# A change to a kernel

A Trainium2 kernel in raw Bass. Each change is traced through the code before it is run; then its result is given, and at the end why.

## The inputs

From the reference program:

~~~python
kernel_name = 'mk_adj_preln_d4_adj_r2_3b94be'
~~~

The reference program's inputs, by name, type and shape:

~~~text
x: float32 [8, 1024, 128]
adj: int32 [1024, 1024]
L0_gnn_Ws: float32 [128, 64]
L0_gnn_Wt: float32 [128, 64]
L0_gnn_Wc: float32 [128, 128]
L1_gnn_Wq: float32 [128, 128]
L1_gnn_Wk: float32 [128, 128]
L1_gnn_Wv: float32 [128, 128]
L1_gnn_Wo: float32 [128, 128]
L1_gnn_bo: float32 [128]
L2_gnn_W: float32 [128, 128]
L2_gnn_a: float32 [256, 1]
L2_gnn_node_weights: float32 [1024]
L2_gnn_node_bias: float32 [1024]
L2_gnn_ln_gamma: float32 [128]
L2_gnn_ln_beta: float32 [128]
L3_gnn_W: float32 [128, 128]
L3_gnn_a: float32 [256, 1]
~~~

## The kernel

This version passes the check below. Parts that the changes do not touch are left out, as marked.

~~~python
from contextlib import ExitStack
import numpy as np
import concourse.bass as bass
from concourse import mybir
from concourse.alu_op_type import AluOpType as ALU
ACT = mybir.ActivationFunctionType
F32, F16, BF16, I32 = mybir.dt.float32, mybir.dt.float16, mybir.dt.bfloat16, mybir.dt.int32
P = 128
B = 8
N = 1024
D = 128
T = N // P
HALF = 512
BIG = 1.0e30
EPS = 1e-5
SPLIT = 64.0
VSCALE = 256.0
SHIFT = 1024.0
PBIAS = float(12 * np.log(2.0))
ALPHA = 0.2
def build(nc, x, adj, adj_t, w_st, w_c, w_q, w_k, w_v, w_o, b_o, w_2, a_2, nw, nb, gamma, beta, w_3, w_3t, a_3, out):
    with ExitStack() as ctx:
        x_sb = ctx.enter_context(nc.sbuf_tensor("x_sb", [P, B * T, D], F32))
        mask_a = ctx.enter_context(nc.sbuf_tensor("mask_a", [P, T, N], BF16))
        mask_t = ctx.enter_context(nc.sbuf_tensor("mask_t", [P, T, N], BF16))
        ident_f = ctx.enter_context(nc.sbuf_tensor("ident_f", [P, P], F32))
        ident_b = ctx.enter_context(nc.sbuf_tensor("ident_b", [P, P], BF16))
        ident_h = ctx.enter_context(nc.sbuf_tensor("ident_h", [P, P], F16))
        shared = dict(x_sb=x_sb, mask_a=mask_a, mask_t=mask_t, ident_f=ident_f, ident_b=ident_b, ident_h=ident_h)
        set_up(nc, x, adj, adj_t, **shared)
        score_layer(nc, Score("L0", heads=1, maps=2, work_banks=1, rot=2, pool=(3,)),
                    dict(qk=[w_st], v=w_c), **shared)
        score_layer(nc, Score("L1", heads=4, maps=4, work_banks=2, rot=4, pool=(1, 4, 7)),
                    dict(qk=[w_q, w_k], v=w_v, o=w_o, b=b_o), **shared)
        gat_layer(nc, Gat("L2", gated=True), dict(v=w_2, s=a_2, gate=nw, shift=nb, gamma=gamma, beta=beta), **shared)
        gat_layer(nc, Gat("L3", gated=False), dict(v=w_3, vt=w_3t, s=a_3), **shared)
        finish(nc, x_sb, out)
def set_up(nc, x, adj, adj_t, x_sb, mask_a, mask_t, ident_f, ident_b, ident_h):
    RING = 4
    with ExitStack() as ctx:
        ring = ctx.enter_context(nc.sbuf_tensor("adj_ring", [P, RING, N], I32))
        x_in = ctx.enter_context(nc.semaphore("x_in"))
        adj_in = [ctx.enter_context(nc.semaphore(f"adj_in{r}")) for r in range(RING)]
        masked = ctx.enter_context(nc.semaphore("masked"))
        blank = ctx.enter_context(nc.semaphore("blank"))
        block = ctx.enter_context(nc.Block())
        @block.sync
        def _(sp):
            for k in range(2 * T):
                if k >= RING:
                    sp.wait_ge(masked, k - RING + 1)
                src = (adj, adj_t)[k // T]
                nc.sync.dma_start(ring[:, k % RING], src[(k % T) * P:(k % T + 1) * P, :]).then_inc(adj_in[k % RING], 16)
        @block.scalar
        def _(act):
            for b in range(B):
                nc.scalar.dma_start(x_sb[:, b * T:(b + 1) * T], x[b].rearrange("(t p) d -> p t d", p=P)).then_inc(x_in, 16)
            act.wait_ge(x_in, 16 * B)
        @block.vector
        def _(dve):
            for k in range(2 * T):
                dve.wait_ge(adj_in[k % RING], 16 * (k // RING + 1))
                nc.vector.tensor_scalar((mask_a, mask_t)[k // T][:, k % T], ring[:, k % RING], 0.0, -BIG,
                                        ALU.is_le, ALU.mult).then_inc(masked, 1)
        @block.gpsimd
        def _(pool):
            for ident in (ident_f, ident_b, ident_h):
                nc.gpsimd.memset(ident[:], 0.0).then_inc(blank, 1)
            for k, ident in enumerate((ident_f, ident_b, ident_h)):
                pool.wait_ge(blank, k + 1)
                nc.gpsimd.affine_select(out=ident[:], in_=ident[:], compare_op=ALU.not_equal, fill=1.0,
                                        base=0, pattern=[[-1, P]], channel_multiplier=1)
class Score:
    def __init__(self, name, heads, maps, work_banks, rot, pool):
        self.name, self.heads, self.maps, self.work_banks, self.rot, self.pool = name, heads, maps, work_banks, rot, pool
        self.batches = maps // heads
        self.iters = B // self.batches
        self.steps = T * maps
        self.dh = D // heads
        self.multi = heads > 1
        self.mrow = 96 if self.multi else 64
        self.projections = 4 if self.multi else 2
        self.vw = 2 * self.dh + 1
        self.aw = self.vw if self.multi else self.dh + 1
        self.acc_per_bank = 4 if self.multi else 3
        self.acc_banks = -(-T // self.acc_per_bank)
        self.root_lag = 2 if self.multi else 1
        self.pre = list(range(-(rot + 24) if self.multi else -(rot + 14), 0))
    def norm_at(self, part, s, later=0):
        if self.multi:
            return 0 if part == "pre" and s == self.pre[0] + later else 1 if part == "body" and s == 1 + later else None
        m, t = divmod(s - later + self.rot + 14, T)
        return m if t == 0 and m >= 0 and (part != "last" or m < self.maps) else None
    def work(self, part, s):
        prologue = [("T", 0), ("T", 1)] + [("QK", k) for k in range(self.projections)] + [("V", 0), ("V", 1)]
        got = []
        if self.multi:
            if part == "pre" and s - self.pre[0] < 10:
                j = s - self.pre[0] - 2
                return [(kind, 0, k) for kind, k in prologue[j:j + 1]] if j >= 0 else []
            m, t = divmod(s + self.rot + 12, T)
            if t == 0:
                got += [("M", m - 1, 0), ("M", m - 1, 1)]
            got += [("S1", m, 2 * t), ("S1", m, 2 * t + 1)]
            got = [g for g in got if g[1] >= 0 and (part != "last" or g[1] < self.maps)]
            if part == "body" and 4 <= s < 12:
                got.append((prologue[s - 4][0], 1, prologue[s - 4][1]))
            if part != "pre":
                got = {29: [("OT", 0, 0)], 30: [("OT", 0, 1)], 31: [("WO", 0, 0), ("WO", 0, 1)]}.get(s, []) + got
            return got
        m, t = divmod(s + self.rot + 8, T)
        first, count = [(0, 1), (1, 2), (3, 1), (4, 2), (6, 1), (7, 1), (8, 0), (8, 0)][t]
        if t == 6:
            got += [("M", m, 0), ("M", m, 1)]
        for k in range(first, first + count):
            got += [("S1", m, 2 * k), ("S1", m, 2 * k + 1)]
        m, t = divmod(s + self.rot + 13, T)
        first, count = {0: (0, 2), 1: (2, 2), 3: (4, 1), 4: (5, 1)}.get(t, (0, 0))
        got += [(kind, m, k) for kind, k in prologue[first:first + count]]
        return [g for g in got if g[1] >= 0 and (part != "last" or g[1] < self.maps)]
    def uses(self, part):
        steps = self.pre if part == "pre" else range(self.steps)
        return [g for s in steps for g in self.work(part, s)]
def rsqrt_steps(pool, nc, mean_var, rvar, guess, rstd, root_s, done, var_ready, tick):
    NEWTON = 4
    WAITS = 3 + 4 * NEWTON - 1
    tmp = guess[:].bitcast(F32)
    def inverse_root(b):
        k = [b * WAITS]
        def step(instruction):
            instruction.then_inc(root_s, 1)
# ... lines 132 to 148 left out
def score_layer(nc, sc, w, x_sb, mask_a, mask_t, ident_f, ident_b, ident_h):
    NS, S, L, dh, multi = sc.maps, sc.steps, sc.name, sc.dh, sc.multi
    PLACES = 4
    EXP_SCALE = 1.0 / SPLIT ** 2 / (float(np.sqrt(dh)) if multi else 1.0)
    KH = sc.projections + 2
    N_QK = len(w["qk"])
    N_ST = 1 if multi else 2
    S1_ROWS = [96] if multi else [128, 64]
    S2_ROWS = [97] if multi else [128, 65]
    USES = {part: sc.uses(part) for part in ("pre", "body", "last")}
    N_PRE, N_BODY = len(USES["pre"]), len(USES["body"])
    assert N_BODY % sc.work_banks == 0
    with ExitStack() as ctx:
        def sb(name, shape, dt):
            return ctx.enter_context(nc.sbuf_tensor(f"{L}_{name}", shape, dt))
        def ps(name, shape, dt=F32):
            return ctx.enter_context(nc.psum_tensor(f"{L}_{name}", shape, dt))
        def sem(name):
            return ctx.enter_context(nc.semaphore(f"{L}_{name}"))
# ... lines 168 to 179 left out
        stage_lo = [sb(f"stage_lo{k}", [P, N], F16) for k in range(N_QK)]
        stage_v = sb("stage_v", [P, sc.heads, T, sc.vw], F16)
        st_q = [[sb(f"st_q{m}_{k}", [P, N], F16) for k in range(N_ST)] for m in range(NS)]
        st_k = [[sb(f"st_k{m}_{k}", [P, N], F16) for k in range(N_ST)] for m in range(NS)]
# ... lines 184 to 236 left out
        plo_pool = sem("plo_pool")
        av_done = sem("av_done")
        acc_lo = sem_multi("acc_lo")
        ep_s = sem("ep_s")
        acc_free = sem("acc_free")
        o_ready = sem_multi("o_ready")
        xb_ready = sem_multi("xb_ready")
        def map_no(i, m):
            return i * NS + m
        def batch_no(i, m):
            return i * sc.batches + m // sc.heads
        def wait_released(eng, i, kind, m, k):
            if kind == "T":
                eng.wait_ge(h_ready, 2 * (i * sc.batches + m) + k + 1)
            elif kind == "QK":
                eng.wait_ge(qk_ready, sc.projections * (i * sc.batches + m) + k + 1)
            elif kind == "V":
                eng.wait_ge(v_ready, 2 * (i * sc.batches + m) + k + 1)
            elif kind == "S1":
                eng.wait_ge(s1_done, 2 * T * map_no(i, m) + k + 1)
            elif kind == "M":
                eng.wait_ge(m_row, 2 * map_no(i, m) + k + 1)
            elif kind == "OT":
                eng.wait_ge(ot_ready, 2 * i + k + 1)
            elif kind == "WO":
                eng.wait_ge(x_done, 2 * i + k + 1)
        def use_no(part, i, n):
            return n if part == "pre" else N_PRE + i * N_BODY + n
        def bank_of(part, n):
            return (n if part == "pre" else N_PRE + n) % sc.work_banks
        def pooled(t):
            return sum(a <= t for a in sc.pool)
        def wait_low(eng, i, u):
            m, t = divmod(u, T)
            if t in sc.pool:
                eng.wait_ge(plo_pool, map_no(i, m) * pooled(T - 1) + pooled(t))
            else:
                eng.wait_ge(plo_dve, map_no(i, m) * (T - pooled(T - 1)) + t + 1 - pooled(t))
        def parts(eng, body):
            body("pre", 0, sc.pre)
            with eng.Fori(0, sc.iters - 1) as i:
                body("body", i, range(S))
            body("last", sc.iters - 1, range(S))
        def has(part, u):
            return u >= 0 and (part != "last" or u < S)
        block = ctx.enter_context(nc.Block())
        @block.sync
        def _(sp):
            for dst, src in [*zip(w_qk, w["qk"]), (w_v, w["v"])] + ([(w_o, w["o"]), (b_o, w["b"])] if multi else []):
                sp.dma_start(dst[:], src).then_inc(w_in, 16)
            sp.wait_ge(ready, 1)
            def fill_stack(i, m):
                slot, h = m % NS, m % sc.heads
                sp.wait_ge(qk_ready, sc.projections * batch_no(i, m) + sc.projections)
                if multi:
                    rows = slice(h * dh, (h + 1) * dh)
                    moves = [(st_q[slot][0], stage_hi[0], rows, 0), (st_q[slot][0], stage_hi[0], rows, dh),
                             (st_q[slot][0], stage_lo[0], rows, 2 * dh), (st_k[slot][0], stage_hi[1], rows, 0),
                             (st_k[slot][0], stage_lo[1], rows, dh), (st_k[slot][0], stage_hi[1], rows, 2 * dh)]
                else:
                    q, k = slice(0, 64), slice(64, 128)
                    moves = [(st_q[slot][0], stage_hi[0], q, 0), (st_q[slot][0], stage_lo[0], q, 64),
                             (st_k[slot][0], stage_hi[0], k, 0), (st_k[slot][0], stage_hi[0], k, 64),
                             (st_q[slot][1], stage_hi[0], q, 0), (st_k[slot][1], stage_lo[0], k, 0)]
                for dst, src, rows, at in moves:
                    sp.dma_start(dst[at:at + rows.stop - rows.start, :], src[rows, :]).then_inc(st_in[slot], 16)
            def fill_values(i, m):
                sp.wait_ge(v_ready, 2 * batch_no(i, m) + 2)
                sp.dma_start(v_sl[m % NS][:], stage_v[:, m % sc.heads]).then_inc(v_in[m % NS], 16)
            def body(part, i, steps):
                for s in steps:
                    if multi and part == "pre" and s == steps[0]:
                        for m in range(NS):
                            fill_stack(i, m)
                            fill_values(i, m)
                    elif multi and part == "body" and s in (13, 14, 21, 28):
                        m = (13, 14, 21, 28).index(s)
                        sp.wait_ge(av_done, (map_no(i, m) + 1) * T)
                        fill_stack(i, NS + m)
                        fill_values(i, NS + m)
                    elif not multi:
                        m, t = divmod(s + sc.rot + 10, T)
                        if t == 0 and m >= 0 and (part != "last" or m < NS):
                            if m >= NS:
                                sp.wait_ge(s2_full, map_no(i, m - 1) * T)
                            fill_stack(i, m)
                        m, t = divmod(s + sc.rot + 8, T)
                        if t == 0 and m >= 0 and (part != "last" or m < NS):
                            if m >= NS:
                                sp.wait_ge(av_done, map_no(i, m - 1) * T)
                            fill_values(i, m)
            parts(sp, body)
        @block.tensor
        def _(pe):
            pe.wait_ge(ready, 2)
            def take_bank(part, i, n):
                uses, back = USES[part], n - sc.work_banks
                if back >= 0:
                    wait_released(pe, i, *uses[back])
                elif part != "pre":
                    wait_released(pe, 0, *USES["pre"][N_PRE + back])
                    wait_released(pe, i - 1, *USES["body"][N_BODY + back])
                return wk[:, bank_of(part, n)]
            def work(part, i, n, kind, m, k):
                bank = take_bank(part, i, n)
                if kind == "T":
                    pe.wait_ge(ln_ready, T * (i * sc.batches + m) + 4 * k + 4)
                    for t in range(4):
                        last = pe.transpose(bank[:, t * P:(t + 1) * P], hn[:, 4 * k + t], ident_f[:])
                elif kind == "QK":
                    pe.wait_ge(h_ready, 2 * (i * sc.batches + m) + 2)
                    last = pe.matmul(bank, w_qk[k // 2][:], h_t[:, k % 2 * HALF:(k % 2 + 1) * HALF], start=True,
                                     stop=True)
                elif kind == "V":
                    for t in range(4):
                        last = pe.matmul(bank[:, t * P:(t + 1) * P], h_t[:, (4 * k + t) * P:(4 * k + t + 1) * P], w_v[:],
                                         start=(t == 0), stop=(t == 3), skip_group_check=True)
                elif kind == "S1":
                    slot, t, half = m % NS, k // 2, k % 2
                    if k == 0:
                        pe.wait_ge(st_in[slot], (i + m // NS + 1) * 6 * 16)
                    for j, r in enumerate(S1_ROWS):
                        last = pe.matmul(bank, st_q[slot][j][0:r, t * P:(t + 1) * P],
                                         st_k[slot][j][0:r, half * HALF:(half + 1) * HALF],
                                         start=(j == 0), stop=(j == N_ST - 1))
                elif kind == "M":
                    pe.wait_ge(m_col, map_no(i, m) + 1)
                    for t in range(4):
                        last = pe.matmul(bank[sc.mrow:sc.mrow + 1, t * P:(t + 1) * P],
                                         mneg[:, m % NS, 4 * k + t:4 * k + t + 1], ident_h[:], start=(t == 0),
                                         stop=(t == 3), skip_group_check=True)
                elif kind == "OT":
                    pe.wait_ge(o_ready, map_no(i, NS))
                    for t in range(4):
                        last = pe.transpose(bank[:, t * P:(t + 1) * P], o[:, 4 * k + t], ident_f[:])
                elif kind == "WO":
                    pe.wait_ge(ot_ready, 2 * i + k + 1)
                    for t in range(4):
                        last = pe.matmul(bank[:, t * P:(t + 1) * P], o_t[:, (4 * k + t) * P:(4 * k + t + 1) * P], w_o[:],
                                         start=(t == 0), stop=(t == 3), skip_group_check=True)
                last.then_inc(wk_full, 1)
            def values(part, i, u):
                m, t = divmod(u, T)
                slot = m % NS
                if t == 0:
                    pe.wait_ge(v_in[slot], (i + m // NS + 1) * 16)
                    pe.wait_ge(acc_free, map_no(i, m) + 1)
                pe.wait_ge(phi_done, i * S + u + 1)
                wait_low(pe, i, u)
                v = v_sl[slot]
                for n in range(T):
                    hi = p_hi[:, u % PLACES, n * P:(n + 1) * P]
                    lo = p_lo[:, u % PLACES, n * P:(n + 1) * P]
                    first = t == 0 and n % sc.acc_per_bank == 0
                    pe.matmul(acc_tile(n, 0, sc.aw), hi, v[:, t, 0:sc.aw], start=first, stop=False,
                              skip_group_check=True)
                    if not multi:
                        pe.matmul(acc_tile(n, 0, dh), hi, v[:, t, dh + 1:], start=False, stop=False,
                                  skip_group_check=True)
                    last = pe.matmul(acc_tile(n, 0, dh + 1), lo, v[:, t, 0:dh + 1], start=False, stop=(t == T - 1),
                                     skip_group_check=True)
                last.then_inc(av_done, 1)
            def scores(part, i, u):
                m, t = divmod(u, T)
                slot = m % NS
                if u >= 2:
                    pe.wait_ge(phi_done, i * S + u - 1)
                if t == 0:
                    pe.wait_ge(m_row, 2 * map_no(i, m) + 2)
                for half in range(2):
                    cols = slice(half * HALF, (half + 1) * HALF)
                    pe.matmul(s2[:, u % 2, cols], ident_b[:], mask_t[:, t, cols], start=True, stop=False)
                    for j, r in enumerate(S2_ROWS):
                        last = pe.matmul(s2[:, u % 2, cols], st_k[slot][j][0:r, t * P:(t + 1) * P],
                                         st_q[slot][j][0:r, cols], start=False, stop=(j == N_ST - 1))
                last.then_inc(s2_full, 1)
            def body(part, i, steps):
                n = 0
                for s in steps:
                    for kind, m, k in sc.work(part, s):
                        work(part, i, n, kind, m, k)
                        n += 1
                    if has(part, s + sc.rot):
                        values(part, i, s + sc.rot)
                    if has(part, s + sc.rot + 2):
                        scores(part, i, s + sc.rot + 2)
            parts(pe, body)
        @block.scalar
        def _(act):
            act.wait_ge(ready, 1)
            def work(part, i, n, kind, m, k):
                bank = wk[:, bank_of(part, n)]
                act.wait_ge(wk_full, use_no(part, i, n) + 1)
                b = i * sc.batches + m
                if kind == "T":
                    act.activation(h_t[:, k * HALF:(k + 1) * HALF], bank, ACT.Relu).then_inc(h_ready, 1)
                elif kind == "OT":
                    act.activation(o_t[:, k * HALF:(k + 1) * HALF], bank, ACT.Copy).then_inc(ot_ready, 1)
                elif kind == "QK":
                    if k == 0 and not (part == "pre" and m == 0):
                        for slot in (range(NS) if multi else [(m - 1) % NS]):
                            act.wait_ge(st_in[slot], (i + 1 if multi else i + (m - 1) // NS + 1) * 6 * 16)
                    act.activation(stage_hi[k // 2][:, k % 2 * HALF:(k % 2 + 1) * HALF], bank, ACT.Copy)\
                       .then_inc(hi_done, 1)
                elif kind == "V":
                    if k == 0 and not (part == "pre" and m == 0):
                        for slot in (range(NS) if multi else [(m - 1) % NS]):
                            act.wait_ge(v_in[slot], (i + 1 if multi else i + (m - 1) // NS + 1) * 16)
                    act.activation(stage_v[:, :, 4 * k:4 * k + 4, 0:dh].rearrange("p h t d -> p t h d"),
                                   bank.rearrange("p (t h d) -> p t h d", t=4, h=sc.heads), ACT.Copy)\
                       .then_inc(hi_done, 1)
            def probabilities(part, i, u):
                act.wait_ge(s2_full, i * S + u + 1)
                if u >= PLACES:
                    wait_low(act, i, u - PLACES)
                act.activation(p32[:, u % PLACES], s2[:, u % 2], ACT.Exp, bias=pbias[:], scale=EXP_SCALE)\
                   .then_inc(p32_done, 1)
                act.activation(p_hi[:, u % PLACES], s2[:, u % 2], ACT.Exp, bias=pbias[:], scale=EXP_SCALE)\
                   .then_inc(phi_done, 1)
            def low_columns(i, m):
                act.wait_ge(av_done, (map_no(i, m) + 1) * T)
                act.wait_ge(acc_free, map_no(i, m) + 1)
                for bank in range(sc.acc_banks):
                    src, tiles = acc_cols(bank, dh + 1, sc.aw)
                    act.activation(lo_sum[:, tiles], src, ACT.Copy).then_inc(acc_lo, 1)
            def body(part, i, steps):
                n = 0
                for s in steps:
                    for kind, m, k in sc.work(part, s):
                        if kind in ("T", "QK", "V", "OT"):
                            work(part, i, n, kind, m, k)
                        n += 1
                    u = s + sc.rot
                    if multi and has(part, u) and u % T == T - 1:
                        low_columns(i, u // T)
                    if has(part, u + 2):
                        probabilities(part, i, u + 2)
            parts(act, body)
        @block.vector
        def _(dve):
            dve.memset(pbias[:], PBIAS).then_inc(acc_free, 1)
            for m in range(NS):
                dve.memset(st_k[m][-1][sc.mrow:sc.mrow + 1, :], SHIFT)
            dve.memset(stage_v[:, :, :, dh], VSCALE).then_inc(ready, 1)
            dve.wait_ge(w_in, 16 * (N_QK + 1 + 2 * multi))
            for t in w_qk:
                dve.tensor_scalar(t[:], t[:], SPLIT, None, ALU.mult)
            dve.tensor_scalar(w_v[:], w_v[:], VSCALE, None, ALU.mult).then_inc(ready, 1)
            def norm_stats(i, m):
# ... lines 486 to 495 left out
            def norm_rows(i, m):
# ... lines 497 to 499 left out
                for t in range(T):
                    dve.tensor_scalar(hn[:, t], x_sb[:, b * T + t], mean_var[:, t, 0:1], rstd[:, t:t + 1],
                                      ALU.subtract, ALU.mult).then_inc(ln_ready, 1)
            def work(part, i, n, kind, m, k):
                bank = wk[:, bank_of(part, n)]
                half = slice(k % 2 * HALF, (k % 2 + 1) * HALF)
                if kind == "QK":
                    dve.wait_ge(hi_done, (i * sc.batches + m) * KH + k + 1)
                    dve.tensor_tensor(stage_lo[k // 2][:, half], bank, stage_hi[k // 2][:, half], ALU.subtract)\
                       .then_inc(qk_ready, 1)
                elif kind == "V":
                    dve.wait_ge(hi_done, (i * sc.batches + m) * KH + sc.projections + k + 1)
                    tiles = slice(4 * k, 4 * k + 4)
                    dve.tensor_tensor(stage_v[:, :, tiles, dh + 1:].rearrange("p h t d -> p t h d"),
                                      bank.rearrange("p (t h d) -> p t h d", t=4, h=sc.heads),
                                      stage_v[:, :, tiles, 0:dh].rearrange("p h t d -> p t h d"),
                                      ALU.subtract).then_inc(v_ready, 1)
                elif kind == "S1":
                    g = m % NS
                    dve.wait_ge(wk_full, use_no(part, i, n) + 1)
                    dve.sem_inc(tick_dve, 1)
                    dve.tensor_tensor_reduce(junk[:, bank_of(part, n)], bank, mask_a[:, k // 2, half], 1.0, -3.0e38, ALU.add, ALU.max,
                                             mx_half[:, g, k % 2, k // 2:k // 2 + 1]).then_inc(s1_done, 1)
                    if k == 2 * T - 1:
                        dve.wait_ge(s1_done, 2 * T * (map_no(i, m) + 1))
                        dve.tensor_tensor(mx[:, g], mx_half[:, g, 0], mx_half[:, g, 1], ALU.max).then_inc(mx_s, 1)
                        dve.wait_ge(mx_s, map_no(i, m) + 1)
                        dve.tensor_scalar(mneg[:, g], mx[:, g], -1.0 / SHIFT, None, ALU.mult).then_inc(m_col, 1)
                elif kind == "M":
                    dve.wait_ge(wk_full, use_no(part, i, n) + 1)
                    dve.tensor_copy(st_q[m % NS][-1][sc.mrow:sc.mrow + 1, half], bank[sc.mrow:sc.mrow + 1, :])\
                       .then_inc(m_row, 1)
                elif kind == "WO":
                    dve.wait_ge(wk_full, use_no(part, i, n) + 1)
                    dve.wait_ge(xb_ready, i + 1)
                    xs = x_sb[:, bass.ds(i * T + 4 * k, 4)]
                    dve.tensor_tensor(xs, xs, bank.rearrange("p (t d) -> p t d", t=4), ALU.add).then_inc(x_done, 1)
            def low_parts(i, u):
                dve.wait_ge(phi_done, i * S + u + 1)
                dve.tensor_tensor(p_lo[:, u % PLACES], p32[:, u % PLACES], p_hi[:, u % PLACES], ALU.subtract)\
                   .then_inc(plo_dve, 1)
            def head_output(i, m):
                g, h = map_no(i, m), m % sc.heads
                for bank in range(sc.acc_banks):
                    dve.wait_ge(acc_lo, g * sc.acc_banks + bank + 1)
# ... lines 545 to 552 left out
            def batch_output(i, m):
                g = map_no(i, m)
                dve.wait_ge(av_done, (g + 1) * T)
                for bank in range(sc.acc_banks):
                    den, tiles = acc_cols(bank, dh, dh + 1)
                    last = dve.reciprocal(rec[:, tiles].unsqueeze(2), den)
                last.then_inc(ep_s, 1)
                dve.wait_ge(ep_s, g + 1)
                for t in range(T):
                    xs = x_sb[:, g * T + t]
                    last = dve.scalar_tensor_tensor(out=xs, in0=acc_tile(t, 0, dh), scalar=rec[:, t:t + 1], in1=xs,
                                                    op0=ALU.mult, op1=ALU.add)
                last.then_inc(acc_free, 1)
            def body(part, i, steps):
                n = 0
                for s in steps:
                    if sc.norm_at(part, s) is not None:
                        norm_stats(i, sc.norm_at(part, s))
                    if sc.norm_at(part, s, sc.root_lag) is not None:
                        norm_rows(i, sc.norm_at(part, s, sc.root_lag))
                    for kind, m, k in sc.work(part, s):
                        work(part, i, n, kind, m, k)
                        n += 1
                    u = s + sc.rot
                    if has(part, u + 2) and (u + 2) % T not in sc.pool:
                        low_parts(i, u + 2)
                    if has(part, u) and u % T == T - 1:
                        (head_output if multi else batch_output)(i, u // T)
            parts(dve, body)
        @block.gpsimd
        def _(pool):
            if multi:
                pool.wait_ge(w_in, 16 * (N_QK + 3))
            def low_parts(i, u):
                pool.wait_ge(phi_done, i * S + u + 1)
                pool.tensor_tensor(p_lo[:, u % PLACES], p32[:, u % PLACES], p_hi[:, u % PLACES], ALU.subtract)\
                    .then_inc(plo_pool, 1)
            inverse_root = rsqrt_steps(pool, nc, mean_var, rvar, guess, rstd, root_s, rstd_ready, var_ready, tick_pool)
            def add_bias(b):
                pool.wait_ge(ln_ready, T * (b + 1))
                xs = x_sb[:, bass.ds(b * T, T)]
                pool.tensor_tensor(xs, xs, b_o[:].unsqueeze(1).to_broadcast([P, T, D]), ALU.add).then_inc(xb_ready, 1)
            def body(part, i, steps):
                for s in steps:
                    if sc.norm_at(part, s) is not None:
                        inverse_root(i * sc.batches + sc.norm_at(part, s))
                    if multi and sc.norm_at(part, s, sc.root_lag + 1) is not None:
                        add_bias(i + sc.norm_at(part, s, sc.root_lag + 1))
                    u = s + sc.rot + 2
                    if has(part, u) and u % T in sc.pool:
                        low_parts(i, u)
            parts(pool, body)
def finish(nc, x_sb, out):
    with nc.semaphore("stored") as stored, nc.Block() as block:
        @block.sync
        def _(sp):
            for b in range(B):
                sp.dma_start(out[b].rearrange("(t p) d -> p t d", p=P), x_sb[:, b * T:(b + 1) * T]).then_inc(stored, 16)
            sp.wait_ge(stored, 16 * B)
class Gat:
    maps, steps, iters, LAG = 2, 2 * T, B // 2, 2
    def __init__(self, name, gated):
        self.name, self.gated = name, gated
        self.pre = list(range(-16, 0))
        first = -13 if gated else -11
        self.order = {first: [("T", 0), ("T", 1)], first + 1: [("V", 0), ("V", 1)],
                      -8: [("SB", 0), ("SB", 1)], -7: [("SC", 0), ("SA", 0), ("SA", 1)],
                      -2: [("CR", 0), ("CR", 1)]}
        if gated:
            self.order[-9] = [("T2", 0), ("T2", 1)]
        self.first = first
    def lead(self, part, s, n):
        m, t = divmod(s + self.LAG + n, T)
        return m if t == 0 and m >= 0 and (part != "last" or m < self.maps) else None
    def work(self, part, s):
        return [(kind, self.lead(part, s, -at), k) for at in sorted(self.order, reverse=True)
                if self.lead(part, s, -at) is not None for kind, k in self.order[at]]
    def uses(self, part):
        steps = self.pre if part == "pre" else range(self.steps)
        return [g for s in steps for g in self.work(part, s)]
def gat_layer(nc, sc, w, x_sb, mask_a, mask_t, ident_f, ident_b, ident_h):
    S, L, gated, NS = sc.steps, sc.name, sc.gated, sc.maps
    PLACES = 4
    USES = {part: sc.uses(part) for part in ("pre", "body", "last")}
    N_PRE, N_BODY = len(USES["pre"]), len(USES["body"])
    VW = D + 1
    APB = 3
    ACC_BANKS = -(-T // APB)
    with ExitStack() as ctx:
        def sb(name, shape, dt):
            return ctx.enter_context(nc.sbuf_tensor(f"{L}_{name}", shape, dt))
        def ps(name, shape, dt=F32):
            return ctx.enter_context(nc.psum_tensor(f"{L}_{name}", shape, dt))
        def sem(name):
            return ctx.enter_context(nc.semaphore(f"{L}_{name}"))
# ... lines 648 to 731 left out
        av_done = sem("av_done")
# ... lines 733 to 756 left out
        def parts(eng, body):
            body("pre", 0, sc.pre)
            with eng.Fori(0, sc.iters - 1) as i:
                body("body", i, range(S))
            body("last", sc.iters - 1, range(S))
        def has(part, u):
            return u >= 0 and (part != "last" or u < S)
        block = ctx.enter_context(nc.Block())
        @block.sync
        def _(sp):
            loads = [(w_v, w["v"])]
            loads += [(w_s, w["s"]), (gate, w["gate"]), (shift, w["shift"]), (gamma, w["gamma"]), (beta, w["beta"])] \
                if gated else [(w_vt, w["vt"]), (a_s, w["s"])]
            for dst, src in loads:
                sp.dma_start(dst[:], src).then_inc(w_in, 16)
            sp.wait_ge(ready, 2)
            def body(part, i, steps):
                for s in steps:
                    m = sc.lead(part, s, 6)
                    if m is not None:
                        sp.wait_ge(staged, per_stage * (i * NS + m + 1))
                        sp.sem_inc(tick_sp, 1)
                        if part != "pre":
                            sp.wait_ge(acc_free, i * NS + m)
                        sp.dma_start(v_sl[m % 2][:], stage_v[:]).then_inc(v_in[m % 2], 16)
            parts(sp, body)
        @block.tensor
        def _(pe):
            if gated:
                pe.wait_ge(ready, 3)
            else:
                pe.wait_ge(w_in, 16 * 3)
                pe.matmul(wk[:, 0:2], w_vt[:], a_s[:], start=True, stop=True).then_inc(fold, 1)
                pe.wait_ge(ready, 3)
            def work(part, i, n, kind, m, k):
                b = i * NS + m
                if n > 0:
                    wait_released(pe, i, *USES[part][n - 1])
                elif part != "pre":
                    wait_released(pe, 0, *USES["pre"][-1])
                    wait_released(pe, i - 1, *USES["body"][-1])
                half = slice(k * HALF, (k + 1) * HALF)
# ... lines 799 to 826 left out
                last.then_inc(wk_full, 1)
            def values(part, i, u):
                m, t = divmod(u, T)
                if t == 0:
                    pe.wait_ge(v_in[m % 2], (i + m // 2 + 1) * 16)
                    pe.wait_ge(acc_free, i * NS + m + 1)
                pe.wait_ge(p_done, i * S + u + 1)
                for n in range(T):
                    last = pe.matmul(acc_tile(n, 0, VW), p[:, u % PLACES, n * P:(n + 1) * P], v_sl[m % 2][:, t],
                                     start=(t == 0 and n % APB == 0), stop=(t == T - 1), skip_group_check=True)
                last.then_inc(av_done, 1)
            def scores(part, i, u):
                m, t = divmod(u, T)
                if u >= 2:
                    pe.wait_ge(z_done, i * S + u - 1)
                if t == 0:
                    pe.wait_ge(cr_ready, 2 * (i * NS + m) + 2)
                for half in (slice(0, HALF), slice(HALF, N)):
                    pe.matmul(s2[:, u % 2, half], ident_b[:], mask_t[:, t, half], start=True, stop=False)
                    last = pe.matmul(s2[:, u % 2, half], ones[:], c_row[:, m % 2, half], start=False, stop=True)
                last.then_inc(s2_full, 1)
            def body(part, i, steps):
                n = 0
                for s in steps:
                    for kind, m, k in sc.work(part, s):
                        work(part, i, n, kind, m, k)
                        n += 1
                    if has(part, s):
                        values(part, i, s)
                    if has(part, s + sc.LAG):
                        scores(part, i, s + sc.LAG)
            parts(pe, body)
        @block.scalar
        def _(act):
            act.wait_ge(ready, 3)
            def work(part, i, n, kind, m, k):
                act.wait_ge(wk_full, use_no(part, i, n) + 1)
                b = i * NS + m
                half = slice(k * HALF, (k + 1) * HALF)
                if kind == "T":
                    act.activation(h_t[:, half], wk[:], ACT.Copy if gated else ACT.Relu).then_inc(h_ready, 1)
                elif kind == "V":
                    dst = raw if gated else stage_v
                    if not gated and k == 0 and not (part == "pre" and m == 0):
                        act.wait_ge(v_in[(m - 1) % 2], (i + (m - 1) // 2 + 1) * 16)
                    act.activation(dst[:, 4 * k:4 * k + 4, 0:D], wk[:].rearrange("p (t d) -> p t d", t=4), ACT.Copy)\
                       .then_inc(v_ready, 1)
                elif kind == "T2":
                    act.activation(v_t[:, half], wk[:], ACT.Copy).then_inc(t2_ready, 1)
                elif kind == "SC":
                    if m >= 2:
                        act.wait_ge(p_done, (b - 1) * T)
                    cols = wk[:, 0:2 * T].rearrange("p (t s) -> p t s", s=2)
                    act.activation(s1_col[:, m % 2].unsqueeze(2), cols[:, :, 0:1], ACT.Copy)
                    act.activation(s2_rise[:, m % 2].unsqueeze(2), cols[:, :, 1:2], ACT.Copy, scale=1.0 - ALPHA)
                    act.activation(s2_slope[:, m % 2].unsqueeze(2), cols[:, :, 1:2], ACT.Copy, scale=ALPHA)\
                       .then_inc(sc_ready, 1)
                elif kind == "SB":
                    act.activation(s2_all[:, m % 2, half], wk[:], ACT.Copy).then_inc(sb_ready, 1)
                elif kind == "SA":
                    act.activation(s1_all[:, m % 2, half], wk[:], ACT.Copy).then_inc(sa_ready, 1)
                elif kind == "CR":
                    act.activation(c_row[:, m % 2, half], wk[0:1, :], ACT.Copy).then_inc(cr_ready, 1)
            def rises(i, u):
                m, t = divmod(u, T)
                if t == 0:
                    act.wait_ge(sa_ready, 2 * (i * NS + m) + 2)
                act.activation(r[:, u % PLACES], s1_all[:, m % 2], ACT.Relu, bias=s2_rise[:, m % 2, t:t + 1],
                               scale=1.0 - ALPHA).then_inc(r_done, 1)
            def probabilities(i, u):
                m, t = divmod(u, T)
                act.wait_ge(z_done, i * S + u + 1)
                act.activation(p[:, u % PLACES], z[:, u % PLACES], ACT.Exp, bias=s2_slope[:, m % 2, t:t + 1])\
                   .then_inc(p_done, 1)
            def elu(i, m):
                act.wait_ge(acc_free, i * NS + m + 2)
                act.activation(neg[:], hp[:], ACT.Relu, scale=-1.0).then_inc(neg_s, 1)
                act.wait_ge(neg_s, i * NS + m + 1)
                act.activation(neg[:], neg[:], ACT.Exp, scale=-1.0).then_inc(elu_ready, 1)
            def body(part, i, steps):
                n = 0
                for s in steps:
                    for kind, m, k in sc.work(part, s):
                        work(part, i, n, kind, m, k)
                        n += 1
                    if has(part, s + sc.LAG):
                        rises(i, s + sc.LAG)
                    if has(part, s + sc.LAG - 1):
                        probabilities(i, s + sc.LAG - 1)
                    if gated and has(part, s) and s % T == T - 1:
                        elu(i, s // T)
            parts(act, body)
        @block.vector
        def _(dve):
# ... lines 921 to 1002 left out
            def output(i, m):
                b = i * NS + m
                dve.wait_ge(av_done, (b + 1) * T)
                for bank in range(ACC_BANKS):
                    n = min(APB, T - bank * APB)
                    den = acc[:, bank, 0:n * VW].rearrange("p (t c) -> p t c", t=n)[:, :, D:VW]
                    last = dve.reciprocal(rec[:, bank * APB:bank * APB + n].unsqueeze(2), den)
                last.then_inc(xa_s, 1)
                dve.wait_ge(xa_s, (b + 1) if not gated else 2 * b + 1)
                for t in range(T):
                    xs = x_sb[:, b * T + t]
# ... lines 1014 to 1026 left out
            def body(part, i, steps):
                for s in steps:
                    for at, act_on in ((14 if gated else 12, norm_stats), (13 if gated else 11, norm_rows)):
                        if sc.lead(part, s, at) is not None:
                            act_on(i, sc.lead(part, s, at))
                    if gated and sc.lead(part, s, 11) is not None:
                        project_stats(i, sc.lead(part, s, 11))
                    if gated and sc.lead(part, s, 10) is not None:
                        project_rows(i, sc.lead(part, s, 10))
                    for at in (6, 5, 4, 3):
                        if sc.lead(part, s, at) is not None:
                            for t in (2 * (6 - at), 2 * (6 - at) + 1):
                                neighbours(i, sc.lead(part, s, at), t)
                    if has(part, s + sc.LAG):
                        sums(i, s + sc.LAG)
                    if has(part, s) and s % T == T - 1:
                        output(i, s // T)
            parts(dve, body)
        @block.gpsimd
        def _(pool):
            pool.wait_ge(w_in, 16 * (6 if gated else 3))
            root = rsqrt_steps(pool, nc, mean_var, rvar, guess, rstd, root_s, rstd_ready, var_ready, tick_pool)
            if gated:
                root2 = rsqrt_steps(pool, nc, mean_var2, rvar2, guess2, rstd2, root2_s, rstd2_ready, var2_ready,
                                    tick_pool)
            def body(part, i, steps):
                for s in steps:
                    m = sc.lead(part, s, 14 if gated else 12)
                    if m is not None:
                        root(i * NS + m)
                    m = sc.lead(part, s, 13)
                    if gated and m is not None:
                        pool.wait_ge(ln_dve, i * NS + m + 1)
                        pool.tensor_tensor(hn[:], hn[:], shift[:].unsqueeze(2).to_broadcast([P, T, D]), ALU.add)\
                            .then_inc(ln_ready, 1)
                    m = sc.lead(part, s, 11)
                    if gated and m is not None:
                        root2(i * NS + m)
                    m = sc.lead(part, s, 10)
                    if gated and m is not None:
                        b = i * NS + m
                        pool.wait_ge(n2_ready, b + 1)
                        pool.tensor_tensor(raw[:], raw[:], gamma[:].unsqueeze(1).to_broadcast([P, T, D]), ALU.mult)\
                            .then_inc(gb_s, 1)
                        if not (part == "pre" and m == 0):
                            pool.wait_ge(v_in[(m - 1) % 2], (i + (m - 1) // 2 + 1) * 16)
                        pool.wait_ge(gb_s, b + 1)
                        pool.tensor_tensor(stage_v[:, :, 0:D], raw[:], beta[:].unsqueeze(1).to_broadcast([P, T, D]),
                                           ALU.add).then_inc(staged, 1)
            parts(pool, body)
def kernel(x, adj, L0_gnn_Ws, L0_gnn_Wt, L0_gnn_Wc, L1_gnn_Wq, L1_gnn_Wk, L1_gnn_Wv, L1_gnn_Wo, L1_gnn_bo, L2_gnn_W,
# ... lines 1078 to 1094 left out
    args = {k: nc.dram_tensor(k, v.shape, mybir.dt.from_np(v.dtype), kind="ExternalInput").ap() for k, v in arrays.items()}
    out = nc.dram_tensor("out", (B, N, D), F32, kind="ExternalOutput").ap()
# ... lines 1097 to 1099 left out
~~~

## The check

Each version is built for the chip and then run in the instruction-level simulator with its race detector on. The run must end, and the outputs must be finite and agree with the reference within bounds. A version can fail by a data race, a semaphore race, a deadlock, NaN or inf, wrong values, a read of memory that it has not written, or a refusal by the build. The simulator fills memory that was never written with NaN and refuses most reads of bytes that still belong to an earlier tile. The race detector takes semaphore waits and drains, with what follows from them, as order. Queue order serves between TensorE's matmuls and transposes, except in the row-tile case below; on another engine it does not order a compute instruction's write after an earlier compute instruction's read, whatever the distance. It also counts as data races, when nothing orders them, two engines on one PSUM bank and 32-partition quadrant, reads included; two matmuls from different row tiles of one tiling mode into one bank and quadrant; and two Pool instructions in which different Q7 cores both read or both write the same 16 partitions, the cores being counted from each operand's start partition. A wait on an engine's compute instruction covers its earlier compute instructions. Most reads of SBUF or PSUM bytes last written under another tensor's name are refused, padding included.

## Change 1, to the kernel above

~~~diff
--- before.py
+++ after.py
@@ -28,9 +28,9 @@
         ident_h = ctx.enter_context(nc.sbuf_tensor("ident_h", [P, P], F16))
         shared = dict(x_sb=x_sb, mask_a=mask_a, mask_t=mask_t, ident_f=ident_f, ident_b=ident_b, ident_h=ident_h)
         set_up(nc, x, adj, adj_t, **shared)
-        score_layer(nc, Score("L0", heads=1, maps=2, work_banks=1, rot=2, pool=(3,)),
+        score_layer(nc, Score("L0", heads=1, maps=2, work_banks=1, rot=0, pool=(1, 3, 5, 7)),
                     dict(qk=[w_st], v=w_c), **shared)
-        score_layer(nc, Score("L1", heads=4, maps=4, work_banks=2, rot=4, pool=(1, 4, 7)),
+        score_layer(nc, Score("L1", heads=4, maps=4, work_banks=2, rot=3, pool=(1, 3, 5, 7)),
                     dict(qk=[w_q, w_k], v=w_v, o=w_o, b=b_o), **shared)
         gat_layer(nc, Gat("L2", gated=True), dict(v=w_2, s=a_2, gate=nw, shift=nb, gamma=gamma, beta=beta), **shared)
         gat_layer(nc, Gat("L3", gated=False), dict(v=w_3, vt=w_3t, s=a_3), **shared)
@@ -71,6 +71,7 @@
                 nc.gpsimd.affine_select(out=ident[:], in_=ident[:], compare_op=ALU.not_equal, fill=1.0,
                                         base=0, pattern=[[-1, P]], channel_multiplier=1)
 class Score:
+    LOW, AHEAD = 2, 3
     def __init__(self, name, heads, maps, work_banks, rot, pool):
         self.name, self.heads, self.maps, self.work_banks, self.rot, self.pool = name, heads, maps, work_banks, rot, pool
         self.batches = maps // heads
@@ -85,38 +86,40 @@
         self.acc_per_bank = 4 if self.multi else 3
         self.acc_banks = -(-T // self.acc_per_bank)
         self.root_lag = 2 if self.multi else 1
-        self.pre = list(range(-(rot + 24) if self.multi else -(rot + 14), 0))
+        self.pre = list(range(-(rot + 24) if self.multi else -(rot + 16), 0))
+    def before(self, s, n):
+        return divmod(s + self.rot + self.AHEAD + n, T)
     def norm_at(self, part, s, later=0):
         if self.multi:
             return 0 if part == "pre" and s == self.pre[0] + later else 1 if part == "body" and s == 1 + later else None
-        m, t = divmod(s - later + self.rot + 14, T)
+        m, t = self.before(s - later, 13)
         return m if t == 0 and m >= 0 and (part != "last" or m < self.maps) else None
     def work(self, part, s):
         prologue = [("T", 0), ("T", 1)] + [("QK", k) for k in range(self.projections)] + [("V", 0), ("V", 1)]
-        got = []
         if self.multi:
             if part == "pre" and s - self.pre[0] < 10:
                 j = s - self.pre[0] - 2
                 return [(kind, 0, k) for kind, k in prologue[j:j + 1]] if j >= 0 else []
-            m, t = divmod(s + self.rot + 12, T)
+            m, t = self.before(s, 11)
+            got = [("S1", m, 2 * t), ("S1", m, 2 * t + 1)]
+            m, t = self.before(s, 2)
             if t == 0:
-                got += [("M", m - 1, 0), ("M", m - 1, 1)]
-            got += [("S1", m, 2 * t), ("S1", m, 2 * t + 1)]
+                got += [("M", m, 0), ("M", m, 1)]
             got = [g for g in got if g[1] >= 0 and (part != "last" or g[1] < self.maps)]
             if part == "body" and 4 <= s < 12:
                 got.append((prologue[s - 4][0], 1, prologue[s - 4][1]))
             if part != "pre":
-                got = {29: [("OT", 0, 0)], 30: [("OT", 0, 1)], 31: [("WO", 0, 0), ("WO", 0, 1)]}.get(s, []) + got
+                got += {30: [("OT", 0, 0), ("OT", 0, 1)], 31: [("WO", 0, 0), ("WO", 0, 1)]}.get(s, [])
             return got
-        m, t = divmod(s + self.rot + 8, T)
-        first, count = [(0, 1), (1, 2), (3, 1), (4, 2), (6, 1), (7, 1), (8, 0), (8, 0)][t]
-        if t == 6:
-            got += [("M", m, 0), ("M", m, 1)]
-        for k in range(first, first + count):
-            got += [("S1", m, 2 * k), ("S1", m, 2 * k + 1)]
-        m, t = divmod(s + self.rot + 13, T)
-        first, count = {0: (0, 2), 1: (2, 2), 3: (4, 1), 4: (5, 1)}.get(t, (0, 0))
-        got += [(kind, m, k) for kind, k in prologue[first:first + count]]
+        got = []
+        for n, uses in ((7, [("S1", k) for k in (0, 1, 2)]), (6, [("S1", k) for k in (3, 4, 5)]),
+                        (5, [("S1", k) for k in (6, 7, 8)]), (4, [("S1", k) for k in (9, 10, 11)]),
+                        (3, [("S1", k) for k in (12, 13)]), (2, [("S1", k) for k in (14, 15)]),
+                        (1, [("M", 0), ("M", 1)]), (11, [("T", 0)]), (10, [("T", 1)]), (9, [("QK", 0), ("QK", 1)]),
+                        (8, [("V", 0), ("V", 1)])):
+            m, t = self.before(s, n)
+            if t == 0:
+                got += [(kind, m, k) for kind, k in uses]
         return [g for g in got if g[1] >= 0 and (part != "last" or g[1] < self.maps)]
     def uses(self, part):
         steps = self.pre if part == "pre" else range(self.steps)
@@ -279,6 +282,13 @@
             body("last", sc.iters - 1, range(S))
         def has(part, u):
             return u >= 0 and (part != "last" or u < S)
+        def ordered(part, s):
+            got = [(kind, m, k) for kind, m, k in sc.work(part, s)]
+            if has(part, s + sc.rot):
+                got.insert(2, ("values", 0, 0))
+            if has(part, s + sc.rot + sc.AHEAD):
+                got.insert(sc.work_banks == 1, ("scores", 0, 0))
+            return got
         block = ctx.enter_context(nc.Block())
         @block.sync
         def _(sp):
@@ -309,18 +319,18 @@
                         for m in range(NS):
                             fill_stack(i, m)
                             fill_values(i, m)
-                    elif multi and part == "body" and s in (13, 14, 21, 28):
-                        m = (13, 14, 21, 28).index(s)
-                        sp.wait_ge(av_done, (map_no(i, m) + 1) * T)
-                        fill_stack(i, NS + m)
-                        fill_values(i, NS + m)
+                    elif multi and part == "body" and s == 0:
+                        for m in range(NS):
+                            sp.wait_ge(av_done, (map_no(i, m) + 1) * T)
+                            fill_stack(i, NS + m)
+                            fill_values(i, NS + m)
                     elif not multi:
-                        m, t = divmod(s + sc.rot + 10, T)
+                        m, t = sc.before(s, 8)
                         if t == 0 and m >= 0 and (part != "last" or m < NS):
                             if m >= NS:
                                 sp.wait_ge(s2_full, map_no(i, m - 1) * T)
                             fill_stack(i, m)
-                        m, t = divmod(s + sc.rot + 8, T)
+                        m, t = sc.before(s, 4)
                         if t == 0 and m >= 0 and (part != "last" or m < NS):
                             if m >= NS:
                                 sp.wait_ge(av_done, map_no(i, m - 1) * T)
@@ -413,13 +423,14 @@
             def body(part, i, steps):
                 n = 0
                 for s in steps:
-                    for kind, m, k in sc.work(part, s):
-                        work(part, i, n, kind, m, k)
-                        n += 1
-                    if has(part, s + sc.rot):
-                        values(part, i, s + sc.rot)
-                    if has(part, s + sc.rot + 2):
-                        scores(part, i, s + sc.rot + 2)
+                    for kind, m, k in ordered(part, s):
+                        if kind == "scores":
+                            scores(part, i, s + sc.rot + sc.AHEAD)
+                        elif kind == "values":
+                            values(part, i, s + sc.rot)
+                        else:
+                            work(part, i, n, kind, m, k)
+                            n += 1
             parts(pe, body)
         @block.scalar
         def _(act):
@@ -462,15 +473,16 @@
             def body(part, i, steps):
                 n = 0
                 for s in steps:
-                    for kind, m, k in sc.work(part, s):
-                        if kind in ("T", "QK", "V", "OT"):
-                            work(part, i, n, kind, m, k)
-                        n += 1
+                    for kind, m, k in ordered(part, s):
+                        if kind == "scores":
+                            probabilities(part, i, s + sc.rot + sc.AHEAD)
+                        elif kind != "values":
+                            if kind in ("T", "QK", "V", "OT"):
+                                work(part, i, n, kind, m, k)
+                            n += 1
                     u = s + sc.rot
                     if multi and has(part, u) and u % T == T - 1:
                         low_columns(i, u // T)
-                    if has(part, u + 2):
-                        probabilities(part, i, u + 2)
             parts(act, body)
         @block.vector
         def _(dve):
@@ -566,16 +578,20 @@
             def body(part, i, steps):
                 n = 0
                 for s in steps:
+                    u = s + sc.rot
+                    uses = sc.work(part, s)
+                    for kind, m, k in uses[:2]:
+                        work(part, i, n, kind, m, k)
+                        n += 1
+                    if has(part, u + sc.LOW) and (u + sc.LOW) % T not in sc.pool:
+                        low_parts(i, u + sc.LOW)
+                    for kind, m, k in uses[2:]:
+                        work(part, i, n, kind, m, k)
+                        n += 1
                     if sc.norm_at(part, s) is not None:
                         norm_stats(i, sc.norm_at(part, s))
                     if sc.norm_at(part, s, sc.root_lag) is not None:
                         norm_rows(i, sc.norm_at(part, s, sc.root_lag))
-                    for kind, m, k in sc.work(part, s):
-                        work(part, i, n, kind, m, k)
-                        n += 1
-                    u = s + sc.rot
-                    if has(part, u + 2) and (u + 2) % T not in sc.pool:
-                        low_parts(i, u + 2)
                     if has(part, u) and u % T == T - 1:
                         (head_output if multi else batch_output)(i, u // T)
             parts(dve, body)
@@ -598,7 +614,7 @@
                         inverse_root(i * sc.batches + sc.norm_at(part, s))
                     if multi and sc.norm_at(part, s, sc.root_lag + 1) is not None:
                         add_bias(i + sc.norm_at(part, s, sc.root_lag + 1))
-                    u = s + sc.rot + 2
+                    u = s + sc.rot + sc.LOW
                     if has(part, u) and u % T in sc.pool:
                         low_parts(i, u)
             parts(pool, body)
~~~

### Trace

1. The hunks in order.
 - L0 gets rot 0 and pool (1,3,5,7); L1 gets rot 3 and the same pool.
 - `LOW, AHEAD = 2, 3` are added. L0 `pre` becomes range(-16,0); L1 `pre` becomes range(-27,0).
 - `before`, `norm_at` and `work` re-time the uses of the `wk` banks. Multi OT/WO move to the end of steps 30 and 31.
 - `ordered` inserts "values" at index 2, then "scores" at index 1 (L0) or 0 (L1).
 - SP: the multi refill moves to body s == 0; L0 fills move to before(s,8) and before(s,4).
 - PE and ACT follow `ordered`, with scores and Exp three steps ahead.
 - DVE: two uses, low_parts, the remaining uses, norms, output. Pool: low_parts at u + LOW.

2. PLACES is 4. In step s, PE issues values for u = s+rot and scores for u+3. ACT probabilities(u+3) waits `wait_low(act, i, u - PLACES)`, which is the low part of u-1. That protects p32, but p_hi and p_lo slot (u+3)%4 were read by values(u-1). `scores(u+3)` on PE is issued after values(u-1) in program order, and Exp waits for s2_full of u+3. TensorE matmuls complete in order per the Trainium skill's tensor page, so s2_full covers values(u-1). low_parts(u+3) waits phi_done(u+3), hence the same chain. This closes.

3. s2 has two slots. scores(u+3) waits phi_done `i*S + u' - 1` with u' = u+3, meaning Exp number u'-2 has finished, counting from one. p_hi is the second read of s2, and p32's read precedes it on ACT. This closes.

4. Does this timing deadlock? In step s, scores(u+3) needs Exp(u+1), issued at step s-2. ACT Exp(u+3) needs low(u-1), which DVE or Pool issues at step s-3. values(u) needs low(u), issued at step s-2. All come from earlier steps, so this part has no cycle.

5. L0 single bank: the uses with rot 0 and `before(s,n)=divmod(s+3+n,8)`. For map m, n at t=0 gives s=8m-3-n.
 - Map 0: T0 at -14, T1 at -13, QK0,1 at -12, V0,1 at -11, S1 0-2 at -10, 3-5 at -9, 6-8 at -8, 9-11 at -7, 12-13 at -6, 14-15 at -5, M at -4. Scores m,0 is at -3.
 - norm_at is n=13, s=-16, the first pre step; norm_rows follows at -15 (lag 1). T0 at -14 needs ln_ready 4. This closes.
 - Stack fill is n=8 at s=-11, after qk_ready 2 from step -12. Values fill is n=4 at -7, after V at -11.
 - Map 1: T0 at -6, T1 at -5, QK at -4, V at -3, S1 at -2 to 3, M at 4, scores at 5.
 - Map 2: norm at 0, T at 2 and 3, QK 4, V 5, S1 from 6, M at 12.

6. Does sharing a step alter the order? At s=-6 the list gives S1 12,13 of map 0, then T0 of map 1. take_bank waits on the previous use through `uses`, from the same work(), and PE, ACT and DVE all count n over the same list. N_BODY % 1 == 0 holds. Each map has 16+2+2+2+2=24 uses, so order and count agree.

7. hn and h_t reuse in L0. norm_rows for map 1 is at s=-7 and map 0's transposes ran at -14 and -13. The waits in norm_rows are in left-out lines 497 to 499. h_t for map 1 (T at -6) is overwritten by ACT after wk_full of T; V of map 0 preceded it on PE, so the increment covers the reads. hn: V's increments reach DVE via v_ready's producer before norm_rows, and the transposes are earlier on PE. Both close.

8. L0 slots: st_q and st_k slots for map 2 (slot 0) are filled at s=8*2-3-8=5, waiting `s2_full >= map_no(i,1)*8 = 8`. That covers all eight scores of map 0, and S1 of map 0 is earlier. PE scores u=7 is at s=4, and SP waits at 5. The M row of st_q[-1] row 64 is written by DVE at step 12 after S1. Moves write rows 0..127 of st_q[0] and 0..63 of st_q[1], clear of row 64. M row overwriting: map 2's M comes after wk_full of M, behind map 0's scores on PE. This closes.
 v_sl fill for map 2 at s=16-3-4=9 waits av_done 8, values of map 0 finished at s=7. This closes.

9. L0 staging: QK of map 1 (s=-4) waits st_in of slot 0, issued at -11; V of map 1 (s=-3) waits v_in of slot 0, issued at -7. For the map-2 QK at s=4, ACT waits slot 1's fill: issued at 8-11=-3. V at s=5 waits v_in of slot 1: issued at 1, which waits `av_done >= 8*map_no(i,m-1)` only for m>=2. It is m=1 there, so no wait. In later trips that fill is the m=3 entry at s=17 minus 16, i.e. s = 24-7 = 17, outside the body's 0..15. At s=1 of the body, t: divmod(1+3+4,8)=(1,0), m=1, so `m >= NS` is false.

10. Does m=1 lacking the av_done wait matter for trip i=1? In body s=1, m=1 fills v_sl[1] for map 2i+1. For i=1 this is map 3, over map 1's values, read by PE at s=8..15 of trip 0. Direct wait is only `v_ready >= 2*(2i+1)+2`. V of map 3 runs in body i=1 at s=-3+... : V n=8 gives s=8m-11, so m=1 is s=-3 (pre) and m=3 is s=13 of trip 0. v_ready for map 3 thus comes at step 13 of trip 0, when PE has issued only values up to u=13 or 12. Map 1's values u=13, 14 and 15 come afterwards. Does another SP wait cover them?  The stack fill at s=13 waits `s2_full >= 16`. Scores u=15 are at s=12 and are inserted before that step's values, so this covers values only up to u=11. The earlier v_sl wait at s=9 asks av_done 8. DVE's v_ready chain brings V of map 3 on PE at step 13, and the scores at 13 are for the next trip's u=16. Nothing SP has met covers values u=14 and 15.

11. The collision in lines. SP in trip 1, s=1: `if m >= NS:` is false, then `sp.wait_ge(v_ready, 2 * batch_no(i, m) + 2)` is 2*3+2 = 8, then a DMA into `v_sl[1]`. V of map 3 is in work(step 13) of trip 0 and can complete before values(14), which read `v_sl[1]`, have been issued. Could the loop order them? `with eng.Fori(...)` is per engine, and the printed semaphore counts carry on over trips; no printed barrier stands there. Could v_in? PE's v_in wait orders the first fill before map 1's reads, not those reads before the second fill. Queue order on SP does not concern PE. With the old rot of 2, fills fell at m=2 (s=6) and m=3 (s=14), so both took the av_done wait; the new offset puts one at m=1 in every trip.

12. Remaining places, L1. before(s,11) with rot 3 is s+17: S1 of map 4 begins at s=15, M at 24, scores u=32 at s=26. SP at s=0 waits av_done 8 (values u=7 at s=4), then next-batch qk_ready (steps 6 to 9). ACT's QK wait asks only for the previous fill, so SP stalls without a cycle. Slot 3 waits av_done 32, values at s=28; S1 of map 7 comes at s=39, step 7 of the next trip. That order closes too. OT at step 30 needs head 3's output, made on DVE at s=28 (u=31); left-out head_output lines are not relied on.

13. Weighing: L0's slots, the bank count and L1's fills hold. The fault met first is the unguarded refill of `v_sl[1]` in L0's second trip: map 3's DMA writes are unordered with PE's reads of map 1 at u=14 and 15. The detector counts this on the missing edge, whatever values come out. The forecast is a data race.

Verdict before the run: it fails with a data race (chance of passing: 5 in 100).

### Result

The version failed with a data race.

~~~text
RaceCondition: Single-core race (core 0)
WRITE(L0_v1) without proper synchronization with prior op READ(L0_v1) which is PE instruction #630, but this WRITE is only synchronized with PE instructions through #606. The current op is SDMA packets on HWDGE queue of SP (qSPDynamicHW) engines 0,1,2,3,4,5,6,7,8,9,10,11,12,13,14,15 (#45 on engine 0).
Prior Instruction I-1187 :  PE Matmult out=[dt.float32@L0_acc_set+1153:[[1536, 128], [1, 129]]] in=[dt.float16@L0_v1_set+1285:[[2056, 128], [1, 129]], dt.float16@L0_p_lo_set+1920:[[4096, 128], [1, 128]]] start_tensor_calc=False stop_tensor_calc=False tile_size=(128, 128) tile_position=(0, 0)  update:S[L0_av_done]++1
Current Instruction I-193 :  SP DMACopy wait:S[L0_v_ready]>=R[SP_tmp_190] out=[dt.float16@L0_v1_set:[[2056, 128], [1, 2056]]] in=[dt.float16@L0_stage_v_set:[[2056, 128], [1, 2056]]] queue=qSPDynamicHW mode=Copy oob_is_err=True cce_op=AluOpType.bypass single_packet=False ant_dge_precooked=False  update:S[L0_v_in1]+=16
~~~

## Trying a fix

Steps 10 and 11 found it: the SP write of `L0_v1` is trip 1's refill, PE #630 a map 1 read, ordered only through #606. The repair awaits `av_done` outside `pre`. Relatedly, L1's trip 0 `take_bank` computes `x_done >= -1`; awaiting the last body use gives 0.

~~~diff
--- before.py
+++ after.py
@@ -333,5 +333,5 @@
                         m, t = sc.before(s, 4)
                         if t == 0 and m >= 0 and (part != "last" or m < NS):
-                            if m >= NS:
+                            if part != "pre":
                                 sp.wait_ge(av_done, map_no(i, m - 1) * T)
                             fill_values(i, m)
@@ -346,5 +346,5 @@
                 elif part != "pre":
                     wait_released(pe, 0, *USES["pre"][N_PRE + back])
-                    wait_released(pe, i - 1, *USES["body"][N_BODY + back])
+                    wait_released(pe, i - 1, *USES["body"][-1])
                 return wk[:, bank_of(part, n)]
             def work(part, i, n, kind, m, k):
~~~

At m = 1 the threshold is `16 * i`: zero in trip 0, then every value step through the previous use of `v_sl[1]`. PE issues those in the preceding trip, so no cycle forms. L1 waits for `x_done >= 2 * i`, which covers both WO uses and is issued before the boundary. The printed slot, bank and semaphore counts otherwise close. L1 was not reached, so its new order and the left-out lines are the remaining risk. Chance of passing: 80 in 100.

The patched version passed the check.

The pass confirms that the guarded refill in L0 builds, ends and is race-free in the simulator; the patched version was not run on a chip. The first hunk cures the fault and keeps the new timing. The second was never tested alone, so no run shows that a threshold of -1 fails. It makes L1's first bank use of each later trip wait for WO 1 where WO 0 would do. The printed lines show no other place to mend.

## Why change 1 failed

The rule comes from the code and the result: a refill of `v_sl[1]` must follow PE's last read of the map it replaces. Before the change, both fills in the loop body met `m >= NS` and so took the `av_done` wait.

A chip could be harmed: the Trainium skill's architecture page calls unsynchronised access by independent engines a real hazard, and PE could read map 3's values (not run).

The trace in hindsight. Steps 10 and 11 decided it. Step 10 miscounts the gap. "Nothing SP has met covers values u=14 and 15" leaves out u=13, and "only values up to u=13 or 12" should be 12: `ordered` gives V0, scores, V1, values in step 13, so V1 precedes values(13), the read the message names. Step 13 repeats "at u=14 and 15"; it is u=13 to 15. The result settles the doubt about the loop's back edge in step 11: it does not order this pair. Step 3's "counting from one" is a slip: `phi_done` at `i * S + u - 1` means the Exp of index u-2 counting from zero, which is the last reader of that `s2` slot, so its conclusion stands. Step 7 rested partly on the left-out lines of `norm_rows`, and step 12 set `head_output` aside; the patched version passed with both as they are. Step 12 did not look at L1's bank wait at the trip boundary, where WO, moved to the end of step 31, gives a threshold of -1 in trip 0; no run shows whether that alone fails.

To carry over. When a software-pipelined loop's offset is changed, recompute which index m each guarded refill now meets inside the body: a guard such as `m >= NS` can drop the wait for the slot's reader from the second trip on.
